# A change to a kernel

A Trainium2 kernel in raw Bass. Each change is traced through the code before it is run; then its result is given, and at the end why.

## The inputs

The reference program's inputs, by name, type and shape:

~~~text
L0_attn_x: float32 [8, 256, 128]
L0_attn_gamma: float32 [1, 1, 128]
L0_attn_beta: float32 [1, 1, 128]
L0_attn_w_qkv: float32 [128, 384]
L0_attn_w_out: float32 [128, 128]
L0_attn_b_out: float32 [128]
L0_ffn_Wr: float32 [8, 128]
L0_ffn_br: float32 [8]
L0_ffn_W1: float32 [8, 512, 128]
L0_ffn_b1: float32 [8, 512]
L0_ffn_W2: float32 [8, 128, 512]
L0_ffn_b2: float32 [8, 128]
L0_ffn_ln_w: float32 [128]
L0_ffn_ln_b: float32 [128]
L0_c: float32 [8, 128]
L0_wmod: float32 [128, 768]
L1_attn_weight_qkv: float32 [128, 384]
L1_attn_out_w: float32 [128, 128]
L1_attn_out_b: float32 [128]
L1_ffn_rW: float32 [128, 8]
L1_ffn_rb: float32 [8]
L1_ffn_W1: float32 [8, 128, 512]
L1_ffn_b1: float32 [8, 512]
L1_ffn_W2: float32 [8, 512, 128]
L1_ffn_b2: float32 [8, 128]
L1_ffn_sW1: float32 [2, 128, 512]
L1_ffn_sb1: float32 [2, 512]
L1_ffn_sW2: float32 [2, 512, 128]
L1_ffn_sb2: float32 [2, 128]
L1_c: float32 [8, 128]
L1_wmod: float32 [128, 768]
~~~

## The kernel

This version passes the check below. Parts that the changes do not touch are left out, as marked.

~~~python
from contextlib import ExitStack
import concourse.bass as bass
from concourse import mybir
F32 = mybir.dt.float32
F16 = mybir.dt.float16
I32 = mybir.dt.int32
U32 = mybir.dt.uint32
ALU = mybir.AluOpType
ACT = mybir.ActivationFunctionType
AX_X = mybir.AxisListType.X
PE = mybir.EngineType.PE
SCALAR = mybir.EngineType.Activation
P = 128
D = 128
B = 8
N = 256
GB = 2
G = B // GB
T = GB * N
TT = T // P
# ... lines 21 to 41 left out
ROWS0 = ("ca1", "sa", "ga", "gab", "cb1", "sb", "gblw", "gblb")
ROWS1 = ("ga", "gab", "cb1", "sb", "gb")
NR0, NR1 = len(ROWS0), len(ROWS1)
PLAN = (
    (-4, 0, "b2_high, x_stats 0 0, late_rows, x_stats 0 1, x_rstd 0 0, gate_rows, late_sa, x_rstd 0 1, "
            "late_mods, split_hi 0, split_hi 1, split_hi 2, rows_store0, modulate_tok 0 0, modulate_tok 0 1, "
            "h_stats 0 0, h_stats 0 1, h_rstd 0 0, late_ca, h_rstd 0 1, normalise 0 0, normalise 0 1, "
            "turn_hn 0 0, gate_rows1, turned_hn 0 0, turn_hn 0 1, keys 0 0, turned_hn 0 1, values 0 0, "
            "keys 0 1, rows_store1, values 0 1, key_max 0 0, base 0 0, exp_keys 0 0, copy_v 0 0, "
            "turn_keys 0 0, copy_e 0 0, key_sums 0 0, key_max 0 1, context 0 0, base 0 1, exp_keys 0 1, "
# ... lines 52 to 63 left out
            "x_gblb 0 1, x_rstd 0 2, x_stats 0 3, split_hi 13, gather 0 0 1, modulate_tok 0 2"),
    (-2, 0, "x_rstd 0 3, gather 0 0 2, h_stats 0 2, gather 0 0 3, modulate_tok 0 3, h_rstd 0 2, gather 0 0 4, "
            "normalise 0 2"),
    (-2, 3, "h_stats 0 3"),
    (0, 1, "gather 0 0 5, turn_hn 0 2, h_rstd 0 3, split_lo 11"),
    (1, 0, "turned_hn 0 2"),
    (1, 1, "split_lo 12, next_weights 11, gather 0 0 6, normalise 0 3, next_weights 12, gather 0 0 7, "
            "split_lo 13, turn_hn 0 3, next_weights 13, keys 0 2, gather 0 0 8, turned_hn 0 3, values 0 2, "
            "key_max 0 2, split_hi 14, gather 0 0 9, base 0 2, keys 0 3, exp_keys 0 2, values 0 3, "
# ... lines 73 to 75 left out
    (2, 1, "gather 0 0 11, base 0 3"),
# ... lines 77 to 130 left out
    (30, 2, "add_ffn 0 1, x_rstd 1 0"),
# ... lines 132 to 135 left out
    (33, 2, "x_rstd 1 1, cast_h 1 0"),
    (34, 1, "base 1 0, scatter 0 1 4, bands0 1 0, normalise 1 1"),
    (34, 2, "scatter 0 1 5, low0 1 0, turn_hn 1 1"),
    (35, 0, "turned_hn 1 1"),
    (35, 1, "scatter 0 1 6, sum0 1 0, cast_h 1 1, scatter 0 1 7, base 1 1, bands0 1 1, copy_q 1 0"),
# ... lines 141 to 186 left out
    (60, 2, "x_rstd 1 2, add_ffn 0 3"),
# ... lines 188 to 191 left out
    (63, 2, "x_rstd 1 3, turn_hn 1 2, gather 1 0 7, normalise 1 3, turned_hn 1 2, turn_hn 1 3, gather 1 0 8, "
            "cast_h 1 2, turned_hn 1 3, base 1 2, bands0 1 2, gather 1 0 9, low0 1 2, cast_h 1 3"),
    (63, 3, "base 1 3"),
# ... lines 195 to 292 left out
def build(nc, dram, out):
    with ExitStack() as ctx:
# ... lines 295 to 299 left out
        def sem(name):
            if name not in sems:
                sems[name] = ctx.enter_context(nc.semaphore(name))
            return sems[name]
# ... lines 304 to 315 left out
        X = sb("X", [P, B * N // P, D])
# ... lines 317 to 319 left out
        rows = sb("rows", [P, 2, 2 * GB, NR0, D])
# ... lines 321 to 349 left out
        hn = [sb(f"hn{p}", [P, TT, D]) for p in range(2)]
# ... lines 351 to 411 left out
        h_tok = [flat(bufc[p], 2 * T, [TT, D]) for p in range(2)]
        ctxm = [flat(bufc[p], 3 * T, [GB, D]) for p in range(2)]
        ctxw = [flat(bufc[p], 3 * T + GB * D, [GB, D]) for p in range(2)]
        qctx = [flat(bufq[p], 0, [GB, D]) for p in range(2)]
# ... lines 416 to 432 left out
        outwb = [hn[p][:, 0:GB, :] for p in range(2)]
# ... lines 434 to 441 left out
        def tiles(g):
            return slice(g * TT, (g + 1) * TT)
# ... lines 444 to 449 left out
        def rowg(l, g, name):
            r = rows[:, g // 2, (g % 2) * GB:(g % 2 + 1) * GB, kind(l, name), :]
            return r.unsqueeze(2).broadcast_to([P, GB, TT // GB, D])
        def rowb(l, g, name):
            return rows[:, g // 2, (g % 2) * GB:(g % 2 + 1) * GB, kind(l, name), :]
        def by_batch(a):
            return a.rearrange("p (b t) d -> p b t d", b=GB)
# ... lines 457 to 464 left out
        def nth(l, g):
            return l * G + g + 1
# ... lines 467 to 505 left out
        def rows_sem(l, g):
            return sem(f"rows_in{l}{g // 2}")
        def whole_program(steps):
# ... lines 509 to 517 left out
            do("setup")
# ... lines 519 to 543 left out
        def _(sp):
# ... lines 545 to 555 left out
            def setup():
                at = 2 * B + 2 * D
                sp.dma_start(modin[:, 0:at], dram["modin"][:, 0:at]).then_inc(sem("modin_in0"), 16)
                sp.dma_start(X[:, 0:HT, :], dram["x"][:, 0:HT, :]).then_inc(sem("x_in0"), 16)
# ... lines 560 to 569 left out
                sp.dma_start(X[:, HT:2 * HT, :], dram["x"][:, HT:2 * HT, :]).then_inc(sem("x_in1"), 16)
# ... lines 571 to 579 left out
                             ).then_inc(sem("rows_out0"), 16)
                sp.wait_ge(sem("rows_out0"), 16)
# ... lines 582 to 616 left out
            def out_store(l, g):
                if l:
                    sp.wait_ge(sem("x_out"), g + 1)
                    sp.dma_start(out[:, tiles(g), :], X[:, tiles(g), :]).then_inc(sem("out_done"), 16)
            def finish():
                sp.wait_ge(sem("out_done"), 16 * G)
            whole_program({"setup": setup, "rows_store0": rows_store0, "rows_store1": rows_store1, "next_weights": next_weights, "x_rows": x_rows, "next_rows": next_rows, "y_load": y_load,
                           "out_store": out_store, "finish": finish})
        @block.tensor
        def _(pe):
# ... lines 627 to 643 left out
            def setup():
# ... lines 645 to 660 left out
            def turn_hn(l, g):
                pe.wait_ge(sem("hn"), nth(l, g))
                transposes(bank[g % 2][0], lambda t: hn[g % 2][:, t, :], sem("hn_turned"))
# ... lines 664 to 690 left out
                mm(bank[g % 2][0][:, 0:GB * D], wqT, ctxw[g % 2].rearrange("p b d -> p (b d)")).then_inc(sem("qctx_ready"), 1)
# ... lines 692 to 694 left out
                    pe.wait_ge(sem("qctx"), nth(l, g))
# ... lines 696 to 703 left out
            def turn_h(l, g):
                pe.wait_ge(sem("h2_tok"), nth(l, g))
                transposes(bank[g % 2][0], lambda t: hn[g % 2][:, t, :], sem("h_turned"))
# ... lines 707 to 874 left out
            whole_program({
                "setup": setup, "late_rows": late_rows, "late_mods": late_mods, "turn_hn": turn_hn, "keys": keys, "values": values, "turn_keys": turn_keys,
# ... lines 877 to 883 left out
        def _(act):
# ... lines 885 to 890 left out
            def setup():
# ... lines 892 to 1001 left out
            whole_program({
                "setup": setup, "b2_high": b2_high, "late_sa": late_sa, "split_hi": split_hi, "turned_hn": turned_hn, "exp_keys": exp_keys, "copy_v": copy_v,
# ... lines 1004 to 1007 left out
        def _(dve):
            V = nc.vector
            chain = [0]
            def link(ins):
                chain[0] += 1
                ins.then_inc(sem("vector_chain"), 1)
                dve.wait_ge(sem("vector_chain"), chain[0])
# ... lines 1015 to 1021 left out
            def rows_from(h):
                dve.wait_ge(sem("sa_ready"), h + 1)
                src = row_bank(4 * h + 2)[:, :].rearrange("p (b k d) -> p b k d", b=2, k=2)
                V.tensor_scalar(rows[:, h, 2:4, 0, :], src[:, :, 1, :], 1.0, None, ALU.add)
                V.tensor_copy(rows[:, h, 2:4, 1, :], src[:, :, 0, :]).then_inc(sem("ca_made"), 1)
            def gates(l):
# ... lines 1028 to 1033 left out
                for n, g in enumerate((modr[:, 2, :], modr[:, 5, :])):
                    V.tensor_scalar(signr[:, 2 * l + n, :], g, 0.0, 2.0, ALU.is_ge, ALU.mult)
                    last = V.tensor_scalar(magr[:, 2 * l + n, :], g, -1.0, None, ALU.mult)
# ... lines 1037 to 1041 left out
                link(V.scalar_tensor_tensor(out=signr[:, both, :], in0=signr[:, both, :], scalar=1.0, in1=magr[:, both, :],
                                            op0=ALU.subtract, op1=ALU.mult))
                if l == 0:
                    dve.wait_ge(sem("bvec_in"), 16)
                    V.tensor_copy(rowc[:, 2, :], signr[:, 0, :])
                    V.tensor_tensor(rowc[:, 3, :], signr[:, 0, :], bvec[:, 0, :], ALU.mult)
                    V.tensor_scalar(rowc[:, 4, :], modr[:, 4, :], 1.0, None, ALU.add)
                    V.tensor_copy(rowc[:, 5, :], modr[:, 3, :])
                    V.tensor_tensor(rowc[:, 6, :], signr[:, 1, :], bvec[:, 1, :], ALU.mult)
                    V.tensor_tensor(rowc[:, 7, :], signr[:, 1, :], bvec[:, 2, :], ALU.mult).then_inc(sem("rows_made0"), 1)
                else:
                    V.tensor_copy(rowc1[:, 0, :], signr[:, 2, :])
                    V.tensor_tensor(rowc1[:, 1, :], signr[:, 2, :], bvec[:, 3, :], ALU.mult)
                    V.tensor_scalar(rowc1[:, 2, :], modr[:, 4, :], 1.0, None, ALU.add)
                    V.tensor_copy(rowc1[:, 3, :], modr[:, 3, :])
                    V.tensor_copy(rowc1[:, 4, :], signr[:, 3, :]).then_inc(sem("rows_made1"), 1)
            def setup():
                dve.wait_ge(sem("exp_c"), 1)
                link(V.tensor_scalar(sig[:, :], sig[:, :], 1.0, None, ALU.add))
                link(V.reciprocal(sig[:, :], sig[:, :]))
                V.tensor_tensor(silu[:, :], sig[:, :], modin[:, 0:2 * B], ALU.mult).then_inc(sem("silu"), 1)
# ... lines 1063 to 1070 left out
            def gate_rows1():
                dve.wait_ge(sem("mod_cols"), 1)
                gates(1)
                dve.wait_ge(sem("vecs_in"), 16)
                col_ps = pY[:, 3 * D:4 * D]
                gate, sign = sig[:, 0:B], sig[:, B:2 * B]
                V.tensor_scalar(cols[:, 1, :], col_ps[:, B:2 * B], 1.0, None, ALU.add)
                V.tensor_copy(cols[:, 0, :], col_ps[:, 0:B])
                V.tensor_scalar(sign, col_ps[:, 2 * B:3 * B], 0.0, 2.0, ALU.is_ge, ALU.mult)
                link(V.tensor_scalar(gate, col_ps[:, 2 * B:3 * B], -1.0, None, ALU.mult))
                link(V.scalar_tensor_tensor(out=gate, in0=col_ps[:, 2 * B:3 * B], scalar=0.25, in1=gate, op0=ALU.max, op1=ALU.max))
                link(V.scalar_tensor_tensor(out=gate, in0=sign, scalar=1.0, in1=gate, op0=ALU.subtract, op1=ALU.mult))
                V.tensor_scalar(cols[:, 2, :], gate, 1.0 / NSH, None, ALU.mult)
                link(V.tensor_tensor(sb2[:, 1:2], vecs[:, 2:3], vecs[:, 3:4], ALU.add))
                link(V.tensor_scalar(sb2[:, 0:1], sb2[:, 1:2], 1.0 / NSH, None, ALU.mult))
                V.tensor_scalar(cols[:, 3, :], gate, sb2[:, 0:1], None, ALU.mult).then_inc(sem("cols_made"), 1)
            def split_lo(n):
                dve.wait_ge(sem("w1_hi"), n + 1)
                V.scalar_tensor_tensor(out=w1[:, n, 1, :], in0=stage[:, n % STG, :], scalar=WSCALE, in1=w1[:, n, 0, :],
                                       op0=ALU.mult, op1=ALU.subtract).then_inc(sem("w1_lo"), 1)
            def x_stats(l, g):
                if l or g >= 2:
                    dve.wait_ge(sem("logits"), nth(l, g) - 2)
                if l:
                    dve.wait_ge(sem("x_ffn"), g + 1)
                else:
                    dve.wait_ge(sem(f"x_in{g // 2}"), 16)
                stats(lambda t: X[:, g * TT + t, :], g % 2, "x_mv")
            def modulate(l, g, o, scale, shift, done):
                p = g % 2
                for t in range(TT):
                    last = V.scalar_tensor_tensor(out=o[:, t:t + 1, :], in0=X[:, g * TT + t:g * TT + t + 1, :],
                                                  scalar=mv[p][:, t, 0:1], in1=row(l, g, scale, t),
                                                  op0=ALU.subtract, op1=ALU.mult)
                link(last)
                for t in range(TT):
                    last = V.scalar_tensor_tensor(out=o[:, t:t + 1, :], in0=o[:, t:t + 1, :], scalar=rstd[p][:, t:t + 1],
                                                  in1=row(l, g, shift, t), op0=ALU.mult, op1=ALU.add)
                last.then_inc(sem(done), 1)
            def modulate_tok(l, g):
                dve.wait_ge(sem("x_rstd"), nth(l, g))
                dve.wait_ge(sem("sa_made"), g // 2 + 1)
                dve.wait_ge(sem("ca_made"), g // 2 + 1)
                modulate(l, g, h_tok[g % 2], "ca1", "sa", "h_tok")
            def h_stats(l, g):
                dve.wait_ge(sem("h_tok"), nth(l, g))
                stats(lambda t: h_tok[g % 2][:, t, :], g % 2, "h_mv")
            def normalise(l, g):
                p = g % 2
                if l:
                    dve.wait_ge(sem("x_rstd"), nth(l, g))
                else:
                    dve.wait_ge(sem("h_rstd"), nth(l, g))
                for t in range(TT):
                    src = X[:, g * TT + t, :] if l else h_tok[p][:, t, :]
                    last = V.tensor_scalar(hn[p][:, t, :], src, mv[p][:, t, 0:1], rstd[p][:, t:t + 1], ALU.subtract, ALU.mult)
                last.then_inc(sem("hn"), 1)
            def key_max(l, g):
                p = g % 2
                dve.wait_ge(sem("k_ready"), nth(l, g))
                V.tensor_reduce(negmax[p][:, 0:GB], bank[p][1][:, :].rearrange("p (b n) -> p b n", b=GB), AX_X, ALU.max,
                                negate=True).then_inc(sem("negmax"), 1)
            def key_sums(l, g):
                p = g % 2
                dve.wait_ge(sem("exp_done"), nth(l, g))
                link(V.reciprocal(rsum[p][:, 0:GB], esum[p][:, 0:GB]))
                V.tensor_scalar(rsum_s[p][:, 0:GB], rsum[p][:, 0:GB], float(DH) ** -0.5, None,
                                ALU.mult).then_inc(sem("rsum_s"), 1)
            def mask_context(l, g):
                p = g % 2
                dve.wait_ge(sem("ctx_ready"), nth(l, g))
                dve.wait_ge(sem("consts"), 1)
                V.tensor_tensor(ctxm[p], bank[p][0][:, 0:GB * D].rearrange("p (b d) -> p b d", d=D),
                                heads[:, :].unsqueeze(1).broadcast_to([P, GB, D]), ALU.mult).then_inc(sem("ctxm"), 1)
            def scale_context(l, g):
                p = g % 2
                dve.wait_ge(sem("ctxw_ready"), nth(l, g))
                dve.wait_ge(sem("rsum_s"), nth(l, g))
                for b in range(GB):
                    last = V.tensor_scalar(ctxw[p][:, b, :], tc(bank[p][1], b), rsum_s[p][:, b:b + 1], None, ALU.mult)
                last.then_inc(sem("ctxw"), 1)
# ... lines 1152 to 1157 stand in the diff
                p = g % 2
                dve.wait_ge(sem("proj_ready"), nth(l, g))
                dve.wait_ge(sem("x_base"), nth(l, g))
                if l == 0:
                    V.tensor_tensor(X[:, tiles(g), :], bank[p][1][:, :].rearrange("p (t d) -> p t d", d=D), X[:, tiles(g), :],
                                    ALU.add).then_inc(sem("x_att"), 1)
                else:
                    dve.wait_ge(sem("rsum"), g + 1)
                    for t in range(TT):
                        last = V.scalar_tensor_tensor(out=X[:, g * TT + t, :], in0=tc(bank[p][1], t), scalar=rsum[p][:, t:t + 1],
# ... lines 1168 to 1173 stand in the diff
                if l == 0:
                    dve.wait_ge(sem("hn"), nth(l, g))
                    V.tensor_tensor(by_batch(h_tok[p]), by_batch(h_tok[p]), rowg(l, g, "ga"), ALU.mult)
                    link(V.tensor_tensor(x, x, rowg(l, g, "gab"), ALU.add))
                    V.tensor_tensor(x, x, by_batch(h_tok[p]), ALU.add).then_inc(sem("x_base"), 1)
                else:
                    V.tensor_tensor(x, x, rowg(l, g, "gab"), ALU.add).then_inc(sem("x_base"), 1)
            def x_gblb(l, g):
                if l == 0:
                    x = by_batch(X[:, tiles(g), :])
                    dve.wait_ge(sem("h2_tok"), nth(l, g))
                    V.tensor_tensor(x, x, rowg(l, g, "gblb"), ALU.add).then_inc(sem("x_gblb"), 1)
            def gate_w(l, g):
                dve.wait_ge(sem("hn_turned"), nth(l, g))
                dve.wait_ge(sem("outw_in"), 16)
                V.tensor_tensor(outwb[g % 2], outwT[:, :].unsqueeze(1).broadcast_to([P, GB, D]), rowb(l, g, "ga"),
                                ALU.mult).then_inc(sem("outwb"), 1)
            def cast_h(l, g):
                dve.wait_ge(sem("hnT"), nth(l, g))
                V.tensor_copy(h16[g % 2], hnT[g % 2][:, :]).then_inc(sem("h16"), 1)
            def copy_q(l, g):
                dve.wait_ge(sem("sum_ready0"), g + 1)
                V.tensor_scalar(qT[g % 2], bank[g % 2][0][:, :], float(D) ** -0.5, None, ALU.mult).then_inc(sem("q_done"), 1)
            def copy_k(l, g):
                dve.wait_ge(sem("sum_ready1"), g + 1)
                V.tensor_copy(kT[g % 2], bank[g % 2][0][:, :]).then_inc(sem("k_done"), 1)
            def score_max(l, g):
                p = g % 2
                dve.wait_ge(sem("scores"), g + 1)
                for b in range(GB):
                    last = V.tensor_reduce(negmax[p][:, 2 * b:2 * b + 2], bank[p][b][:, :].rearrange("p (j n) -> p j n", j=2),
                                           AX_X, ALU.max, negate=True)
                last.then_inc(sem("negmax"), 1)
            def score_sums(l, g):
                dve.wait_ge(sem("exp_done"), nth(l, g))
                V.reciprocal(rsum[g % 2][:, :], esum[g % 2][:, :]).then_inc(sem("rsum"), 1)
            def copy_prob_v(l, g):
                p = g % 2
                dve.wait_ge(sem("prob_turned"), g + 1)
                V.tensor_copy(probT[p][:, 1, :, :].rearrange("p k n -> p (k n)"), bank[p][1][:, :]).then_inc(sem("probT_v"), 1)
            def x2_stats(l, g):
                dve.wait_ge(sem("x_att"), nth(l, g))
                stats(lambda t: X[:, g * TT + t, :], g % 2, "x2_mv")
            def modulate2(l, g):
                p = g % 2
                dve.wait_ge(sem("x2_rstd"), nth(l, g))
                dve.wait_ge(rows_sem(l, g), 16)
                modulate(l, g, hn[p], "cb1", "sb", "h2_tok")
            def split_h(l, g):
                p = g % 2
                dve.wait_ge(sem("h2_tok"), nth(l, g))
                if l:
                    dve.wait_ge(sem(f"x_rows0{g // 2}"), 32)
                else:
                    dve.wait_ge(sem(f"rows_out{g // 2}"), 16)
                hi, lo = (hsplit[:, g // 2, in_half(g), k * D:(k + 1) * D] for k in range(2))
                link(V.tensor_copy(hi, hn[p][:, :, :]))
                V.tensor_tensor(lo, hn[p][:, :, :], hi, ALU.subtract).then_inc(sem("h2_split"), 1)
            def split_xt(l, g):
                if l:
                    p = g % 2
                    dve.wait_ge(sem("hT"), nth(l, g))
                    V.tensor_tensor(xT[p][:, 1, :], hT[p], xT[p][:, 0, :], ALU.subtract).then_inc(sem("xT"), 1)
            def route_top(l, h):
                dve.wait_ge(sem("logits"), nth(l, 2 * h + 1))
                dve.wait_ge(sem("br_in"), 16)
                dve.wait_ge(sem("route_consts"), 1)
                for p in range(2):
                    last = V.tensor_tensor(lg[:, p * TT:(p + 1) * TT, :],
                                           bank[p][1][:, 0:TT * NE].rearrange("p (t e) -> p t e", e=NE),
                                           br[:, l * NE:(l + 1) * NE].unsqueeze(1).broadcast_to([P, TT, NE]), ALU.add)
                link(last)
                for t in range(HT):
                    last = V.max(top[:, t, :], lg[:, t, :])
                link(last)
                V.tensor_tensor(gap[:, :], top[:, :, 0], top[:, :, 1], ALU.subtract).then_inc(sem("gap"), 1)
                for t in range(HT):
                    last = V.max_index(topi[:, t, :], top[:, t, :], lg[:, t, :])
                link(last)
                link(V.tensor_copy(topf[:, :, :], topi[:, :, 0:2]))
# ... lines 1254 to 1257 left out
                V.tensor_tensor(sel[:, :, :], hot[:, 0, :, :], hot[:, 1, :, :], ALU.add).then_inc(sem("route"), 1)
            def route_weights(l, h):
# ... lines 1260 to 1265 left out
                V.tensor_scalar(p0, th[:, :], 0.5, 0.5, ALU.mult, ALU.add)
                V.tensor_scalar(drop, th[:, :], -1.0, None, ALU.mult).then_inc(sem("pw"), 1)
            def place(l, h):
# ... lines 1269 to 1272 left out
                V.tensor_tensor(ranked[:, :, :].rearrange("p (k t) e -> p k (t e)", k=2), hots,
                                o[:, 64:64 + HT * NE].unsqueeze(1).broadcast_to([P, 2, HT * NE]), ALU.mult)
                link(V.tensor_scalar(nb_raw[:, :], o[:, 128:128 + NE], float(P - 1), None, ALU.add))
                V.tensor_reduce(rank_f[:, :], ranked[:, :, :], AX_X, ALU.add)
                link(V.tensor_scalar(nb[:, :], nb_raw[:, :], 7, None, ALU.arith_shift_right))
                V.tensor_copy(rank_i[:, :], rank_f[:, :])
                link(V.tensor_tensor_scan(out=ends[:, :], data0=ones8[:, :], data1=nb[:, :], initial=0.0,
                                          op0=ALU.mult, op1=ALU.add))
# ... lines 1281 to 1287 left out
                link(V.tensor_tensor(started[:, :, :].rearrange("p (k t) e -> p k (t e)", k=2).rearrange(
                                         "p k (t e) -> p (k t) e", e=NE),
                                     hot[:, :, :, :].rearrange("p k t e -> p (k t) e"),
                                     starts[:, :].unsqueeze(1).broadcast_to([P, n, NE]), ALU.mult))
                V.tensor_reduce(eidf[:, :], past[:, :, :], AX_X, ALU.add)
                link(V.tensor_reduce(first_b[:, :], started[:, :, :], AX_X, ALU.add))
                V.tensor_scalar(eid[:, h, 0:NB], eidf[:, :], float(NE - 1), None, ALU.min).then_inc(sem("eid"), 1)
                link(V.tensor_tensor(block_f[:, :], first_b[:, :], block_i[:, :], ALU.add))
                link(V.tensor_tensor(in_col[:, :, :], iotab[:, :].unsqueeze(1).broadcast_to([P, n, NB]),
                                     block_f[:, :].unsqueeze(2).broadcast_to([P, n, NB]), ALU.is_equal))
                V.tensor_tensor(in_col[:, :, :], in_col[:, :, :],
                                tokens[:, :, :].rearrange("p k t -> p (k t)").unsqueeze(2).broadcast_to([P, n, NB]),
                                ALU.mult).then_inc(sem("placed"), 1)
            def indices(l, h):
                o = bank[1][1][:, 192:192 + NB]
                dve.wait_ge(sem("inverted"), nth_half(l, h))
                V.tensor_scalar(x_raw[:, :], o, float(HT * P - 1), None, ALU.add)
                V.tensor_scalar(second[:, h, :], o, float(HT * P), None, ALU.is_gt)
                link(V.scalar_tensor_tensor(out=eidf[:, :], in0=o, scalar=0.0, in1=spare[:, :], op0=ALU.is_equal, op1=ALU.mult))
                V.tensor_tensor(y_at[:, h, :], eidf[:, :], o, ALU.add)
                V.tensor_scalar(x_at[:, h, :], x_raw[:, :], HT * P - 1, None, ALU.bitwise_and).then_inc(sem("x_at"), 1)
            def turned_x(l, h, i):
# ... lines 1310 to 1320 left out
                link(V.tensor_tensor(w, drop, second[:, h, i:i + n], ALU.mult))
                V.tensor_tensor(w, w, p0, ALU.add).then_inc(sem("wt"), 1)
                V.tensor_copy(xsT[:, ck % 2, 0:size], pT16[:, 0:size]).then_inc(sem("xsT"), 1)
            def keep_y(u, l, h, i):
# ... lines 1325 to 1330 left out
                for b in range(n):
                    last = V.tensor_scalar(ysb[:, ck % 2 * CH + b, :], tc(pY, b), wt[:, ck % 3, b:b + 1], None, ALU.mult)
                last.then_inc(sem("y_kept"), 1)
            def combine(l, g):
# ... lines 1335 to 1337 left out
                link(V.tensor_tensor(y0, y0, y1, ALU.add))
                if l == 0:
                    for k in range(2):
                        last = V.tensor_tensor(y0, y0, hsplit[:, h, in_half(g), k * D:(k + 1) * D], ALU.add)
                        if k == 0:
                            link(last)
                else:
                    last = V.tensor_tensor(by_batch(y0), by_batch(y0), rowg(l, g, "gb"), ALU.mult)
                last.then_inc(sem("z"), 1)
            def z_stats(l, g):
                if l == 0:
                    dve.wait_ge(sem("z"), nth(l, g))
                    stats(lambda t: yg[:, g % 2, 0, t, :], g % 2, "z_mv")
            def add_ffn(l, g):
                p = g % 2
                z = yg[:, p, 0, :, :]
                if l == 0:
                    dve.wait_ge(sem("z_rstd"), nth(l, g))
                    dve.wait_ge(sem("x_gblb"), nth(l, g))
                    for t in range(TT):
                        last = V.scalar_tensor_tensor(out=z[:, t:t + 1, :], in0=z[:, t:t + 1, :], scalar=mv[p][:, t, 0:1],
                                                      in1=row(l, g, "gblw", t), op0=ALU.subtract, op1=ALU.mult)
                    link(last)
                    for t in range(TT):
                        last = V.scalar_tensor_tensor(out=X[:, g * TT + t, :], in0=z[:, t, :], scalar=rstd[p][:, t:t + 1],
                                                      in1=X[:, g * TT + t, :], op0=ALU.mult, op1=ALU.add)
                    last.then_inc(sem("x_ffn"), 1)
                else:
                    dve.wait_ge(sem("z"), nth(l, g))
                    dve.wait_ge(sem("shared_done"), g + 1)
                    V.tensor_tensor(X[:, tiles(g), :], X[:, tiles(g), :], z, ALU.add).then_inc(sem("x_out"), 1)
            def shared_add(g):
                dve.wait_ge(sem("s_turned"), g + 1)
                dve.wait_ge(sem("x2_rstd"), nth(1, g))
                V.tensor_tensor(X[:, tiles(g), :], acc_t(g)[:, :].rearrange("p (t d) -> p t d", d=D), X[:, tiles(g), :],
                                ALU.add).then_inc(sem("shared_done"), 1)
            whole_program({
                "setup": setup, "gate_rows": gate_rows, "late_ca": late_ca, "gate_rows1": gate_rows1, "split_lo": split_lo, "x_stats": x_stats,
                "modulate_tok": modulate_tok, "h_stats": h_stats, "base": base, "gate_w": gate_w,
                "normalise": normalise, "key_max": key_max, "key_sums": key_sums, "mask_context": mask_context,
                "scale_context": scale_context, "copy_qctx": copy_qctx, "add_att": add_att, "cast_h": cast_h,
                "copy_q": copy_q, "copy_k": copy_k, "score_max": score_max, "score_sums": score_sums,
                "copy_prob_v": copy_prob_v, "x2_stats": x2_stats, "modulate2": modulate2, "split_h": split_h,
                "split_xt": split_xt, "route_top": route_top, "route_weights": route_weights, "place": place,
                "indices": indices, "turned_x": turned_x, "keep_y": keep_y, "combine": combine, "z_stats": z_stats,
                "add_ffn": add_ffn, "x_gblb": x_gblb, "shared_add": shared_add})
        @block.gpsimd
        def _(pool):
            O = nc.gpsimd
            chain = [0]
            def link(ins):
                chain[0] += 1
                ins.then_inc(sem("pool_chain"), 1)
                pool.wait_ge(sem("pool_chain"), chain[0])
            def rstd_of(name, which=0):
                def step(l, g):
                    if name != "z" or l == 0:
                        p = g % 2
                        pool.wait_ge(sem(name + "_mv"), nth(l, g))
                        link(O.tensor_tensor(veps[p][:, :], mv[p][:, :, 1], eps[:, which, :], ALU.add))
                        O.tensor_tensor(rstd[p][:, :], veps[p][:, :], neghalf[:, :], ALU.pow).then_inc(sem(name + "_rstd"), 1)
                return step
            def setup():
                O.memset(eps[:, 0, :], LN_EPS)
                O.memset(eps[:, 1, :], LN_EPS_FFN)
                O.memset(neghalf[:, :], -0.5)
                O.memset(ones8[:, :], 1.0)
                O.memset(b2r[:, :], 0.0)
                O.memset(wmid[:, :], 0.0)
                O.memset(wband[:, :, :], 0.0)
                link(O.memset(ident[:, :], 0.0))
                link(O.affine_select(out=ident[:, :], in_=ident[:, :], compare_op=ALU.not_equal, fill=1.0, base=0,
                                     pattern=[[-1, P]], channel_multiplier=1))
                link(O.memset(heads[:, :], 0.0))
                for h in range(D // DH):
                    s = slice(h * DH, (h + 1) * DH)
                    link(O.memset(heads[s, s], 1.0))
                O.tensor_copy(ident16[:, :], ident[:, :]).then_inc(sem("consts"), 1)
                pool.wait_ge(sem("consts"), 1)
                O.tensor_tensor(pick[:, :, :], ident[:, 0:2 * NE].unsqueeze(2).broadcast_to([P, 2 * NE, P]),
                                ident[:, BAND:BAND + 2 * NE].unsqueeze(2).broadcast_to([P, 2 * NE, P]), ALU.add
                                ).then_inc(sem("pick_made"), 1)
                O.iota(iota8[:, :], [[1, NE]], base=0, channel_multiplier=0, allow_small_or_imprecise_dtypes=True)
                O.iota(iotab[:, :], [[1, NB]], base=0, channel_multiplier=0, allow_small_or_imprecise_dtypes=True)
                O.iota(iotar[:, :], [[1, P]], base=0, channel_multiplier=0, allow_small_or_imprecise_dtypes=True)
                O.iota(spare[:, :], [[P, NB]], base=1 + 2 * HT * P, channel_multiplier=1, allow_small_or_imprecise_dtypes=True)
                O.iota(tokens[:, :, :], [[HT * P, 2], [1, HT]], base=1, channel_multiplier=HT, allow_small_or_imprecise_dtypes=True)
# ... lines 1425 to 1430 stand in the diff
                    pool.wait_ge(sem("x_at"), nth_half(l, h))
                    pool.wait_ge(sem(f"x_rows{l}{h}"), 32)
                if starts_chunk(i) and ck >= 2:
                    pool.wait_ge(sem("xsT"), ck - 1)
                if l:
                    pool.wait_ge(sem("up"), unit_of(l, h, i) - AHEAD)
                O.indirect_dma_start(out=xrow[:, ck % 2 * CH + PLACE[i], :], out_offset=None, in_=xtok[l][h],
                                     in_offset=bass.IndirectOffsetOnAxis(ap=x_at[:, h, i:i + 1], axis=0)
                                     ).then_inc(sem(f"xs_in{ck % 2}"), 16)
            def scatter(l, h, i):
                ck = chunk_no(l, h, i)
                if starts_chunk(i):
                    pool.wait_ge(sem("y_kept"), ck + 1)
                O.indirect_dma_start(out=ytok[l][h], out_offset=bass.IndirectOffsetOnAxis(ap=y_at[:, h, i:i + 1], axis=0),
# ... lines 1445 to 1451 stand in the diff
    import numpy as np
    import concourse.bacc as bacc
    from concourse.bass_utils import run_bass_kernel_spmd
    v = {k: np.asarray(a) for k, a in inputs.items()}
    l0 = {k[3:]: a for k, a in v.items() if k.startswith("L0_")}
    l1 = {k[3:]: a for k, a in v.items() if k.startswith("L1_")}
    def by_chunk(b):
        return b.reshape(-1, FC, P).transpose(2, 0, 1).reshape(P, -1)
    def down(w):
        return w.reshape(-1, FC, P, D).transpose(0, 2, 1, 3).reshape(-1, P, F)
    w_qkv = l0["attn_w_qkv"]
    arrays = {
        "x": l0["attn_x"].reshape(-1, P, D).transpose(1, 0, 2),
        "modin": np.concatenate([l0["c"].T, l1["c"].T, l0["wmod"], l1["wmod"]], axis=1),
        "bvec": np.stack([l0["attn_b_out"], l0["ffn_ln_w"], l0["ffn_ln_b"], l1["attn_out_b"]]),
        "br": np.concatenate([l0["ffn_br"], l1["ffn_rb"]]),
        "vecs": np.concatenate([l0["attn_gamma"].reshape(D, 1), l0["attn_beta"].reshape(D, 1), l1["ffn_sb2"].T,
                                by_chunk(l0["ffn_b1"]), by_chunk(l1["ffn_b1"]), by_chunk(l1["ffn_sb1"])], axis=1),
        "att0": np.concatenate([w_qkv[:, D:2 * D], w_qkv[:, 2 * D:], l0["attn_w_out"], w_qkv[:, :D].T,
                                l0["ffn_Wr"].T, l1["ffn_rW"]], axis=1),
        "att1": np.concatenate([l1["attn_weight_qkv"], l1["attn_out_w"].T], axis=1),
        "b2": np.concatenate([l0["ffn_b2"], l1["ffn_b2"]]),
        "w1": np.concatenate([l0["ffn_W1"].transpose(0, 2, 1), l1["ffn_W1"], l1["ffn_sW1"]]),
        "w2": np.concatenate([down(l0["ffn_W2"].transpose(0, 2, 1)), down(l1["ffn_W2"]), down(l1["ffn_sW2"])]),
    }
    arrays = {f"in_{n}": np.ascontiguousarray(arrays[n]) for n in INPUTS}
    nc = bacc.Bacc("TRN2", target_bir_lowering=False, num_devices=1)
    dram = {n: nc.dram_tensor(f"in_{n}", arrays[f"in_{n}"].shape, F32, kind="ExternalInput").ap() for n in INPUTS}
    out = nc.dram_tensor("out", (P, B * N // P, D), F32, kind="ExternalOutput").ap()
    build(nc, dram, out)
    r = run_bass_kernel_spmd(nc, [arrays], core_ids=[0])
    return r.results[0]["out"].transpose(1, 0, 2).reshape(B, N, D)
~~~

## The check

Each version is built for the chip and then run in the instruction-level simulator with its race detector on. The run must end, and the outputs must be finite and agree with the reference within bounds. A version can fail by a data race, a semaphore race, a deadlock, NaN or inf, wrong values, a read of memory that it has not written, or a refusal by the build. The simulator fills memory that was never written with NaN and refuses most reads of bytes that still belong to an earlier tile.

## Change 1, to the kernel above

~~~diff
--- before.py
+++ after.py
@@ -1152,6 +1152,7 @@
             def copy_qctx(l, g):
                 p = g % 2
                 dve.wait_ge(sem("qctx_ready"), nth(l, g))
+                dve.wait_ge(rows_sem(l, g), 16)
                 V.tensor_tensor(qctx[p], bank[p][0][:, 0:GB * D].rearrange("p (b d) -> p b d", d=D), rowb(l, g, "ga"),
                                 ALU.mult).then_inc(sem("qctx"), 1)
             def add_att(l, g):
@@ -1168,6 +1169,8 @@
                                                       in1=X[:, g * TT + t, :], op0=ALU.mult, op1=ALU.add)
                     last.then_inc(sem("x_att"), 1)
             def base(l, g):
+                if l == 0 and g < 2:
+                    return
                 p = g % 2
                 x = by_batch(X[:, tiles(g), :])
                 dve.wait_ge(rows_sem(l, g), 16)
@@ -1425,6 +1428,16 @@
                 link(O.memset(ones1[:, :], 1.0))
                 O.affine_select(out=below[:, :], in_=ones16, compare_op=ALU.is_gt, fill=0.0, base=0,
                                 pattern=[[1, P]], channel_multiplier=-1).then_inc(sem("route_consts"), 1)
+            def base(l, g):
+                if l == 0 and g < 2:
+                    x = by_batch(X[:, tiles(g), :])
+                    h = by_batch(h_tok[g])
+                    pool.wait_ge(rows_sem(l, g), 16)
+                    pool.wait_ge(sem("h_tok"), nth(l, g))
+                    link(O.tensor_tensor(x, x, rowg(l, g, "gab"), ALU.add))
+                    pool.wait_ge(sem("hn"), nth(l, g))
+                    link(O.tensor_tensor(h, h, rowg(l, g, "ga"), ALU.mult))
+                    O.tensor_tensor(x, x, h, ALU.add).then_inc(sem("x_base"), 1)
             def gather(l, h, i):
                 ck = chunk_no(l, h, i)
                 if i == 0:
@@ -1445,7 +1458,7 @@
                                      in_=ysb[:, ck % 2 * CH + PLACE[i], :], in_offset=None
                                      ).then_inc(sem(f"y_out{ck % 2}"), 16)
             whole_program({
-                "setup": setup, "x_rstd": rstd_of("x"), "h_rstd": rstd_of("h"),
+                "setup": setup, "base": base, "x_rstd": rstd_of("x"), "h_rstd": rstd_of("h"),
                 "x2_rstd": rstd_of("x2"), "z_rstd": rstd_of("z", 1), "gather": gather, "scatter": scatter})
 INPUTS = ("modin", "x", "bvec", "br", "vecs", "att0", "att1", "b2", "w1", "w2")
 def kernel(**inputs):
~~~

### Trace

1. The diff, hunk by hunk.
   - `copy_qctx` (vector): adds `dve.wait_ge(rows_sem(l, g), 16)` before its read of `rowb(l, g, "ga")`.
   - Vector `base`: returns early for `l == 0 and g < 2`. Two calls lose their waits on the rows, their wait on `hn`, three SBUF operations and the `x_base` increment.
   - Pool `base`: new for those two calls. It reads and writes X tiles 0..7 and `h_tok[0]`, `h_tok[1]`, and reads `rows[:, 0, ...]`. It waits on `rows_in00`, `h_tok`, `hn` and `pool_chain`, and increments `x_base`.
   - Pool's `whole_program` table gains `"base": base`.

2. Constants and operands. T = 2*256 = 512, TT = 4, GB = 2. `X[:, tiles(0), :]` is [P, 4, 128], and `by_batch` makes it [P, 2, 2, 128]. `rowg` gives [P, 2, 2, 128] through a broadcast of `TT // GB` = 2. `h_tok[g]` has the same four tiles; since g < 2, g equals g % 2. These are the shapes and step patterns of the removed vector operations. All operands are in SBUF. The Trainium skill's GPSIMD reference bars this engine from PSUM, which is not touched, and describes two-input `TENSOR_TENSOR` on it. `by_batch`, `rowg`, `rows_sem`, `nth`, `h_tok` are names of the enclosing `build`, visible from the Pool block. No memory is added.

3. Is X ready and free when Pool writes it? The first Pool operation is `x + gab`, after `h_tok >= nth(0, g)`: 1 for g = 0, 2 for g = 1. X was loaded under `x_in0`, on which Pool does not wait. Vector `x_stats(0, g)` waits on `x_in0`, and `modulate_tok` then reads X in its first loop. `link(last)` follows that loop, and only the second loop's last instruction does `last.then_inc(sem(done), 1)` with `done = "h_tok"`. So the load and every modulate read of X precede the increment. `x_stats` precedes `x_rstd`, on which `modulate_tok` waits. `normalise(0, g)` reads `h_tok`, not X, because `src = X... if l else h_tok`. The early X write closes on `h_tok`.

4. May Pool overwrite `h_tok[g]`? Readers are `h_stats(0, g)` and `normalise(0, g)`. The multiply follows `pool.wait_ge(sem("hn"), nth(l, g))`. That increment sits on the last of normalise's four reads, in a FIFO vector queue, and normalise itself waits on `h_rstd`, which depends on `h_mv` from the stats. Both readers are done. The same wait was used by the removed vector code.

5. Dependencies inside Pool. Operation 1 writes X and is linked. Operation 2 writes h and is linked. Operation 3 reads both and increments `x_base`. The skill's GPSIMD page warns that consecutive Pool instructions do not synchronise the Q7 cores; the links supply completion waits for both inputs here. Operation 3 is unlinked, and the next printed Pool steps of the rstd kind touch only `veps`, `mv`, `rstd`, `eps` and `neghalf`. `chain[0]` is shared with `rstd_of` through the same `link`, so its count stays in program order. No partition is crossed.

6. Rows. `kind(0, "gab")` and `kind(0, "ga")` are entries 3 and 2 of ROWS0 for g // 2 = 0. Pool waits `rows_in00` at 16, the threshold of the removed code. `rows_from` writes kinds 0 and 1 only, so it does not overlap them. Which vector reader leaned on the removed wait? `copy_qctx(0, g)` reads "ga"; it now has its own wait. `modulate2` has `rows_sem` too. `x_gblb` follows `h2_tok`, hence `modulate2` for that group, as does `add_ffn` through `x_gblb`. `gate_w` has no rows wait; if it serves layer 1, vector `base 1 g` still waits on that layer's rows, and its place relative to `gate_w` is unchanged. No printed reader is left uncovered.

7. Consumers of the result. `add_att(0, g)` waits `x_base >= nth(0, g)`: 1, then 2. It then reads and writes `X[:, tiles(g), :]` on the vector engine. Pool's third operation carries the increment at completion, so both X writes and the h read are complete.

8. `x_base` is now raised from two engines. Can a vector increment meet `add_att`'s wait early? Vector raises it first in `base 0 2`. Before that, `x_stats 0 2` waits `logits >= 1` and `x_stats 0 3` waits `logits >= 2`. The printed plan puts `x_stats 0 3` before `modulate_tok 0 2` and `base 0 2`. Two logits require groups 0 and 1 to have passed routing input work, which follows `h2_tok`, `modulate2`, `x2_stats` and its `x_att` wait; the logits' PE lines are left out, but `modulate2` is in the vector queue behind `x_att`. Thus `add_att 0 0` and `add_att 0 1` have consumed values 1 and 2 before value 3 is made. Pool raises 1 then 2 in its own order, and operation 1 of `base 0 1` comes after operation 3 of `base 0 0`. Could the second call's increment overtake the first's? `base 0 1` has two links between them. The Pool page warns that a core starts its next share early, yet completion of an instruction requires all eight cores, and each core finishes its share of the earlier one first. The two increments stay in order.

9. Reuse of `h_tok[0]` by `modulate_tok 0 2`. It used to follow base in one queue. Now it follows `x_stats 0 2`, which sits behind `add_att 0 0` and its `x_base` wait, as in step 8. For g = 3, the same holds with `logits >= 2` and `add_att 0 1`. The other views printed in `bufc`, `ctxm` and `ctxw`, start at 3T = 1536 or above, while `h_tok` spans 1024 to 1535, so the vector's `mask_context` and `scale_context` do not overlap a pending Pool write. `qctx` is in `bufq`. `bufc` views in omitted lines cannot be checked.

10. Does a later rows or X transfer rely on the old queue order? `next_rows` is omitted. Layer 1's `base` writes X on the vector engine after layer 0's `add_ffn`, well after `add_att`. Completed vector steps from `add_att` on imply completed Pool bases. Only steps between the old base and `add_att` are weaker: `key_sums`, `mask_context`, `scale_context`, `copy_qctx`, `split_lo`. Their printed outputs are `rsum`, `rsum_s`, `ctxm`, `ctxw`, `qctx` and, from `split_lo`, `w1`, none of which grants use of X or h.

11. Deadlock. In the plan Pool meets `x_rstd 0 0`, `x_rstd 0 1`, `h_rstd 0 0`, `h_rstd 0 1`, then `base 0 0` and `base 0 1`. Both `normalise` calls precede the bases and need only those rstds. The rows come from `gate_rows` and `rows_store0`, earlier in the plan; the load lines are omitted, but the old vector `base 0 0` blocked at that point of its queue on the same semaphore. `x2_rstd 0 0` needs `add_att 0 0`, which needs `base 0 0`; no printed edge points back. `copy_qctx`'s new wait is also met by that same load. Pool `setup` is complete before all of this and does not depend on base.

12. Shared SBUF port. The skill's SBUF page describes blocking between Vector and GpSimd, an exclusive lock for an instruction. It costs time and changes no value. Arithmetic stays fp32 with the sequence x + gab, h * ga, then their sum, as before.

13. Weighing. No fault is established. The riskiest new access is Pool's write of X beside the vector engine's use of it, closed on entry by the `h_tok` wait and on exit by `dve.wait_ge(sem("x_base"), nth(l, g))`. Next is the mixed `x_base` counter, closed by the logits waits of `x_stats 0 2` and `0 3`. The remaining risk is an omitted alias or dispatch line. The forecast is a pass.

Verdict before the run: it passes the check (chance of passing: 88 in 100).

### Result

The version passed the check. It also gave the right result on a Trainium2 chip.

## Why change 1 passed

A near version failed with a data race:

~~~text
RaceCondition: Single-core race (core 0)
READ(rows) without proper synchronization with prior op WRITE(rows) that updates rows_in00 to 16, but this READ only waited on rows_in00 >= 0. The prior op is SDMA packets on HWDGE queue of SP (qSPDynamicHW) engines 0,1,2,3,4,5,6,7,8,9,10,11,12,13,14,15 (#26 on engine 0).
Prior Instruction I-81 :  SP DMACopy wait:S[rows_out0]>=16 out=[dt.float32@rows_set+256:[[8192, 128], [1024, 4], [1, 768]]] in=[dt.float32@rows_dram_set+256:[[0, 128], [1664, 4], [1, 768]]] queue=qSPDynamicHW mode=Copy oob_is_err=True cce_op=AluOpType.bypass single_packet=False ant_dge_precooked=True  update:S[rows_in00]+=16
[cut]
~~~

From that version to this one:

~~~diff
--- before.py
+++ after.py
@@ -1153,4 +1153,5 @@
                 p = g % 2
                 dve.wait_ge(sem("qctx_ready"), nth(l, g))
+                dve.wait_ge(rows_sem(l, g), 16)
                 V.tensor_tensor(qctx[p], bank[p][0][:, 0:GB * D].rearrange("p (b d) -> p b d", d=D), rowb(l, g, "ga"),
                                 ALU.mult).then_inc(sem("qctx"), 1)
~~~

The place that the near version shows exposed is the vector read of `rowb(l, g, "ga")` in `copy_qctx`. In the kernel before the change, `copy_qctx` had no wait on the rows itself. It was covered by `dve.wait_ge(rows_sem(l, g), 16)` in vector `base`, which the plan puts in the vector queue (`base 0 0`) soon after `key_max 0 0`. The change makes that `base` return at once for `l == 0 and g < 2`, so the wait leaves the vector engine. Pool's own wait on the same semaphore orders Pool's reads, not the vector engine's.

The added line `dve.wait_ge(rows_sem(l, g), 16)` in `copy_qctx` restores the order. The near version differs by that line alone. Its message names a READ of `rows` that had waited only for `rows_in00 >= 0`, against the SP DMA I-81 that raises it to 16. The reading instruction is cut; it is likely the `tensor_tensor` of `copy_qctx(0, 0)`. The rule drawn from the message: a read must be ordered after the DMA's write, here by a wait for the full 16 on the vector engine. The DMA skill page agrees that only the full 16 means all data landed.

The moved work is held by Pool's waits on the rows, `h_tok` and `hn`, its two `link` calls, and `x_base` before `add_att`.

The trace in hindsight. The forecast was right. Step 6 decided it: it asked which vector reader leaned on the removed wait and named `copy_qctx`, the line the near version lacks. Steps 3, 4, 5 and 7 close the moved accesses.

Step 13 ranks only new accesses ("The riskiest new access is Pool's write of X"). The access that the near run shows exposed was an old one that lost its cover, the vector read of `rows`; step 6 had closed it, but the ranking omits it.

Two details are wrong without effect on the verdict. Step 10's "Only steps between the old base and `add_att`" leaves out `key_max 0 1`, which the plan prints after `base 0 0`; it writes only `negmax`. Step 12's "as before" does not hold for the order: the removed code multiplied `h_tok` by `ga` before it added `gab` to X. Those two operations are independent, so the values are the same.

Steps 8 and 9 rest on left-out PE lines behind `logits`, step 11 on the omitted row load, and step 10 on unseen uses of the buffers. The pass settles these doubts for the simulator, and the right result on the chip agrees with it for that run.

To carry over. When a step carrying a DMA wait moves from one engine to another, list every later reader of that data on the old engine and check that each is still ordered there after the full count, by a wait on it or through another engine's increment that follows such a wait.
